# A change to a kernel

A Trainium2 kernel in raw Bass. Each change is traced through the code before it is run; then its result is given, and at the end why.

## The inputs

From the reference program:

~~~python
kernel_name = 'mk_flamingo_gated_d2_seqx_r4_493b93'
~~~

The reference program's inputs, by name, type and shape:

~~~text
x: float32 [4, 512, 512]
ctx_2048: float32 [4, 512, 512]
g_xattn: float32 [2]
g_ffn: float32 [2]
L0_xattn_wq: float32 [512, 512]
L0_xattn_bq: float32 [512]
L0_xattn_wkv: float32 [1024, 512]
L0_xattn_bkv: float32 [1024]
L0_xattn_wp: float32 [512, 512]
L0_xattn_bp: float32 [512]
L0_ffn_gate_w: float32 [512, 8]
L0_ffn_w1: float32 [8, 512, 448]
L0_ffn_w2: float32 [8, 448, 512]
L0_ffn_w3: float32 [8, 512, 448]
L0_ffn_sw1: float32 [512, 448]
L0_ffn_sw2: float32 [448, 512]
L0_ffn_sw3: float32 [512, 448]
L0_ffn_expert_bias: float32 [8]
L1_xattn_ln_w: float32 [512]
L1_xattn_ln_b: float32 [512]
L1_xattn_wq: float32 [2048, 512]
L1_xattn_wq_scale: float32 []
L1_xattn_q_in_scale: float32 [512]
L1_xattn_wqx: float32 [2048, 512]
L1_xattn_wqx_scale: float32 []
L1_xattn_qx_in_scale: float32 [512]
L1_xattn_wk: float32 [1024, 512]
L1_xattn_wk_scale: float32 []
L1_xattn_k_in_scale: float32 [512]
L1_xattn_wv: float32 [1024, 512]
L1_xattn_wv_scale: float32 []
L1_xattn_v_in_scale: float32 [512]
L1_xattn_w_kv_x: float32 [2048, 512]
L1_xattn_qln_w: float32 [128]
L1_xattn_qln_b: float32 [128]
L1_xattn_kln_w: float32 [128]
L1_xattn_kln_b: float32 [128]
L1_xattn_qxln_w: float32 [128]
L1_xattn_qxln_b: float32 [128]
L1_xattn_kxln_w: float32 [128]
L1_xattn_kxln_b: float32 [128]
L1_xattn_wproj: float32 [512, 4096]
L1_xattn_proj_w_scale: float32 []
L1_xattn_proj_in_scale: float32 []
L1_xattn_proj_smooth: float32 [4096]
L1_ffn_w_gate_up: float32 [2816, 512]
L1_ffn_w_down: float32 [512, 1408]
L1_ffn_norm_weight: float32 [512]
~~~

## The kernel

This version passes the check below. Parts that the changes do not touch are left out, as marked.

~~~python
import concourse.bass as bass
from concourse import mybir
from contextlib import ExitStack
F32 = mybir.dt.float32
F32R = mybir.dt.float32r
BF16 = mybir.dt.bfloat16
I32 = mybir.dt.int32
U32 = mybir.dt.uint32
U16 = mybir.dt.uint16
ALU = mybir.AluOpType
ACT = mybir.ActivationFunctionType
AX = mybir.AxisListType.X
P = 128
B, S, D = 4, 512, 512
T = B * S
NT = T // P
KT = D // P
# ... lines 18 to 20 left out
def wait(eng, sem, value):
    if not (isinstance(value, int) and value <= 0):
# ... lines 23 to 47 left out
class Links:
    def __init__(self, eng, sem, item, per_item):
        self.eng, self.sem, self.base, self.per_item, self.k = eng, sem, item * per_item, per_item, 0
# ... lines 51 to 56 left out
class Flag:
    def __init__(self, sem, per_item, depth):
        self.sem, self.per_item, self.depth = sem, per_item, depth
    def done(self, n):
        return (n + self.depth + 1) * self.per_item
    def past(self, n, k):
        assert k <= self.depth
        return (n + self.depth + 1 - k) * self.per_item
    def part(self, n, k):
        return (n + self.depth) * self.per_item + k + 1
    def free(self, n):
        return self.past(n, 2)
class Mem:
    def __init__(self, nc, tag):
        self.nc, self.tag, self.ctx, self.flags, self.sems, self.high, self.waited = (
            nc, tag, ExitStack(), [], [], [], None)
    def __enter__(self):
        return self
    def __exit__(self, *a):
        self.ctx.__exit__(*a)
        if a[0] is None and self.sems:
            self.nc.clear_and_free_semaphores(self.sems)
            self.nc.all_engine_barrier()
    def sb(self, name, shape, dt=F32):
        return self.ctx.enter_context(self.nc.sbuf_tensor(f"{self.tag}_{name}", shape, dt))
    def ps(self, name, shape, dt=F32):
        return self.ctx.enter_context(self.nc.psum_tensor(f"{self.tag}_{name}", shape, dt))
    def sem(self, name):
        self.sems.append(self.nc.alloc_semaphore(f"{self.tag}_{name}"))
        return self.sems[-1]
    def flag(self, name, per_item=1, depth=2):
        self.flags.append(Flag(self.sem(name), per_item, depth))
        return self.flags[-1]
    def store_sems(self, name):
        sems = [self.sem(f"{name}{j}") for j in range(2)]
        self.high += sems
        return sems
    def wait_apart(self, eng):
        if self.waited is None:
            self.waited = self.sem("waited")
        eng.sem_inc(self.waited, 1)
    def start_flags(self, eng):
        for f in self.flags:
            eng.sem_inc(f.sem, f.depth * f.per_item)
        for sem in self.high:
            eng.sem_inc(sem, 16)
    def block(self):
        return self.ctx.enter_context(self.nc.Block())
def constants(nc, g, t):
    with Mem(nc, "const") as m:
        s_zero, s_load, s_exp = m.sem("zero"), m.sem("load"), m.sem("expdone")
        raw = m.sb("raw", [P, 4])
        with nc.Block() as block:
# ... lines 110 to 123 left out
            @block.scalar
            def _(act):
                act.wait_ge(s_load, 32)
                nc.scalar.activation(g["tanh_gates"][:], raw[:], ACT.Tanh).then_inc(s_exp, 1)
# ... lines 128 to 134 stand in the diff
        C = m.sb("ctxT", [P, 4, KT, P])
        Chi = m.sb("ctx_hi", [P, 2, KT, S], F32R)
        Clo = m.sb("ctx_lo", [P, 2, KT, S], F32R)
        wkv_raw = m.sb("wkv_raw", [P, KT, 2 * D])
        whi = m.sb("wkv_hi", [P, KT, 2 * D], F32R)
# ... lines 140 to 148 stand in the diff
        bv = m.sb("bias_v", [P, D])
        bk = m.sb("bias_k", [P, KT])
        st = m.sb("bnstat", [P, 6])
        mv = m.sb("meanvar", [P, 2, 2])
# ... lines 153 to 158 left out
        inv = m.sb("inv", [P, 1])
        q2 = m.sb("q2", [P, D])
        hint = m.sb("hint", [P, 2, D], BF16)
        hT = m.sb("hT", [P, 2, KT, P], BF16)
# ... lines 163 to 168 stand in the diff
        Kh = m.sb("kT_hi", [P, 2, S], F32R)
        Kl = m.sb("kT_lo", [P, 2, S], F32R)
        pT = m.ps("pT", [P, KT, P], BF16)
        pQ = m.ps("pQ", [P, D])
        pK = [m.ps(f"pK{j}", [P, S]) for j in range(2)]
        pV = [m.ps(f"pV{j}", [P, D]) for j in range(2)]
        pTq = [m.ps(f"pTq{j}", [P, KT, P]) for j in range(2)]
        x_in = [m.sem(f"x_in{j}") for j in range(3)]
        c_in = [m.sem(f"c_in{j}") for j in range(4)]
        wkv_in = [m.sem(f"wkv_in{j}") for j in range(KT)]
# ... lines 179 to 185 stand in the diff
            m.sem(s) for s in ("tr", "hT", "q_mm", "qa", "q_rows", "tq", "qhi", "qlo"))
# ... lines 187 to 193 stand in the diff
        block = m.block()
        @block.sync
        def _(sp):
            def load_x(n):
# ... lines 198 to 204 left out
            def store_v(n):
                sp.wait_ge(vlo_done, n + 1)
                sp.dma_start(t["v0"][n * P:(n + 1) * P, :],
                             Vp[:, n % 2].bitcast(F32).rearrange("p h w c -> p (h w c)")).then_inc(v_stored[n % 2], 16)
            def store_k(n):
                b, j = divmod(n, BT)
                sp.wait_ge(klo_done, n + 1)
                for part, tile in ((0, Kh), (1, Kl)):
                    sp.dma_start(t["qk0"][1, part, j * P:(j + 1) * P, b * S:(b + 1) * S],
                                 tile[:, n % 2].bitcast(F32)).then_inc(k_stored[n % 2], 16)
            def store_q(n):
                b, j = divmod(n, BT)
                if j == BT - 1:
                    sp.wait_ge(qlo_done, n + 1)
                    for part, tile in ((0, Qh), (1, Ql)):
                        sp.dma_start(t["qk0"][0, part, :, b * S:(b + 1) * S].rearrange("(k p) t -> p k t", p=P),
                                     tile[:, b % 2].bitcast(F32)).then_inc(q_stored[b % 2], 16)
# ... lines 222 to 230 left out
            sp.dma_start(bk[:], t["bkv0"][0:D].rearrange("(k p) -> p k", p=P),
                         allow_slow_non_contiguous=True).then_inc(bk_in, 16)
# ... lines 233 to 236 left out
            sp.dma_start(t["sw0"][0].rearrange("(k p) -> p k", p=P), wscale[:, 0:KT],
                         allow_slow_non_contiguous=True).then_inc(sw_out, 16)
            sp.wait_ge(sw_out, 16)
            sp.dma_start(swq[:], t["sw0"][0, :].partition_broadcast(P)).then_inc(swq_in, 16)
            sp.dma_start(wraw[:, KT:], t["wp0"].rearrange("(k p) c -> p k c", p=P)).then_inc(wp_in, 16)
            for s in range(2, NT + 7):
                if s + 1 < NT:
                    load_x(s + 1)
                if s + 2 < NT:
                    load_ctx(s + 2)
                if 0 <= s - 3 < NT:
                    store_v(s - 3)
# ... lines 249 to 264 stand in the diff
                b, j = divmod(n, BT)
                pool.wait_ge(chi_done, n + 1)
                cols = slice(j * P, (j + 1) * P)
                nc.gpsimd.tensor_tensor(Clo[:, b % 2, :, cols], C[:, n % 4], Chi[:, b % 2, :, cols],
# ... lines 269 to 281 left out
            def v_lo(n):
                r = n % 2
                pool.wait_ge(vhi_done, n + 1)
                nc.gpsimd.tensor_tensor(Vp[:, r, :, 1], Vt[:, r].rearrange("p (h c) -> p h c", c=DH0),
# ... lines 286 to 294 left out
        def _(act):
            def ctx_hi(n):
                b, j = divmod(n, BT)
                act.wait_ge(c_in[n % 4], 16 * (n // 4 + 1))
                if j == 0 and b >= 2:
                    act.wait_ge(k_mm, BT * (b - 1))
                    act.wait_ge(v_mm, BT * (b - 1))
# ... lines 302 to 305 left out
            def w_copy(k):
                act.wait_ge(w_tr, k + 1)
                nc.scalar.copy(wT[k // KT][:, k % KT], pT[:].rearrange("p k t -> p (k t)")).then_inc(w_copied, 1)
# ... lines 309 to 320 left out
            def q_hi(n):
                b, j = divmod(n, BT)
                act.wait_ge(tq_done, n + 1)
                if j == 0 and b >= 2:
                    act.wait_ge(q_stored[b % 2], 32 * (b // 2))
                nc.scalar.mul(Qh[:, b % 2, :, j * P:(j + 1) * P], pTq[n % 2][:], DH0 ** -0.5).then_inc(qhi_done, 1)
            def k_hi(n):
                b, j = divmod(n, BT)
# ... lines 329 to 331 left out
                if n >= 2:
                    act.wait_ge(k_stored[n % 2], 32 * (n // 2))
                nc.scalar.activation(Kh[:, n % 2], pK[n % 2][:], ACT.Identity, bias=bk[:, j:j + 1]).then_inc(khi_done, 1)
            def v_hi(n):
                r = n % 2
                act.wait_ge(v_rows, n + 1)
                if n >= 2:
                    act.wait_ge(v_stored[r], 16 * (n // 2))
                nc.scalar.copy(Vp[:, r, :, 0], Vt[:, r].rearrange("p (h c) -> p h c", c=DH0)).then_inc(vhi_done, 1)
            for s in range(NT + 5):
# ... lines 342 to 358 left out
                if WP_AT + KT < s <= WP_AT + 2 * KT:
                    w_copy(KT + s - WP_AT - KT - 1)
        @block.vector
        def _(dve):
            v = nc.vector
            def weight_quant(o, count, links, in_sem):
                cols = slice(o, o + count)
# ... lines 366 to 369 left out
                v.tensor_scalar(wscale[:, cols], wmax[:, cols], 1.0 / INT8, 1e-8, ALU.mult, ALU.max).then_inc(w_link, 1)
                dve.wait_ge(w_link, links + 2)
                v.reciprocal(winv[:, cols], wscale[:, cols]).then_inc(w_link, 1)
# ... lines 373 to 416 left out
            def scale_q(n):
                c = n % 4
                dve.wait_ge(q_mm, n + 1)
                if n == 0:
                    dve.wait_ge(swq_in, 16)
# ... lines 422 to 429 left out
            def k_lo(n):
                j = n % BT
# ... lines 432 to 434 left out
            def q_lo(n):
                b, j = divmod(n, BT)
                cols = slice(j * P, (j + 1) * P)
                dve.wait_ge(qhi_done, n + 1)
                v.scalar_tensor_tensor(out=Ql[:, b % 2, :, cols], in0=pTq[n % 2][:], scalar=DH0 ** -0.5,
                                       in1=Qh[:, b % 2, :, cols], op0=ALU.mult, op1=ALU.subtract).then_inc(qlo_done, 1)
            for s in range(NT + 5):
# ... lines 442 to 464 left out
                if s == 1:
                    weight_quant(0, KT, 0, wq_in).then_inc(wint_done, 1)
                if WP_AT <= s < WP_AT + KT:
                    o = s - WP_AT
                    last = weight_quant(KT + o, 1, 5 * (o + 1), wp_in)
                    if o == KT - 1:
                        last.then_inc(wint_done, 1)
        @block.tensor
        def _(pe):
            def products_v(n):
                b, j = divmod(n, BT)
                tok = slice(j * P, (j + 1) * P)
# ... lines 477 to 481 left out
                for k in range(KT):
                    for x, w in ((Chi, whi), (Chi, wlo), (Clo, whi)):
                        last = nc.tensor.matmul(pV[n % 2][:], x[:, b % 2, k, tok], w[:, k, D:2 * D],
# ... lines 485 to 487 left out
            def products_k(n):
                b, j = divmod(n, BT)
                cols = slice(j * P, (j + 1) * P)
                pe.wait_ge(clo_done, BT * (b + 1))
# ... lines 492 to 499 left out
            def products_q(n):
                pe.wait_ge(hT_done, n + 1)
                if n == 0:
                    pe.wait_ge(w_copied, KT)
                if n >= 1:
                    pe.wait_ge(qa_done, n)
                for k in range(KT):
                    last = nc.tensor.matmul(pQ[:], hT[:, n % 2, k], wT[0][:, k], start=(k == 0), stop=(k == KT - 1))
                last.then_inc(q_mm, 1)
            def h_transpose(n):
# ... lines 510 to 512 left out
                if n >= WP_AT + KT:
                    pe.wait_ge(w_copied, min(2 * KT, n - WP_AT + 1))
# ... lines 515 to 524 left out
            def w_transpose(k, copies):
                pe.wait_ge(wint_done, 1 + k // KT)
                pe.wait_ge(hT_done, copies)
                if k:
                    pe.wait_ge(w_copied, k)
# ... lines 530 to 533 left out
            for s in range(NT + 4):
                if 0 <= s - 1 < NT:
                    products_v(s - 1)
                if s in (1, 2):
                    for k in (2 * s - 2, 2 * s - 1):
                        pe.wait_ge(wint_done, 1)
                        if k:
                            pe.wait_ge(w_copied, k)
# ... lines 542 to 544 left out
                if s == 2:
                    pe.wait_ge(w_copied, KT)
# ... lines 547 to 549 left out
                    products_k(s - 4)
                if 0 <= s - 2 < NT:
                    h_transpose(s - 2)
                if WP_AT + KT < s <= WP_AT + 2 * KT:
# ... lines 554 to 561 stand in the diff
    N = NG * UN
    with Mem(nc, "b") as m:
        Qs = m.sb("q_stack", [P, 2, HG0, S], F32R)
        Ks = m.sb("k_stack", [P, 2, HG0, S], F32R)
        V = m.sb("v", [P, 2, QT, 2 * P], F32R)
        Pr = m.sb("probs", [P, 4, S])
        PTh = m.sb("probsT_hi", [P, HG0, QT, S], F32R)
        PTl = m.sb("probsT_lo", [P, HG0, QT, S], F32R)
        Os = m.sb("oT", [2 * DH0, 2, S])
        osum = m.sb("o_sum", [P, 2, QT, DH0])
        O = m.sb("o", [P, 2, QT, P])
        nmax = m.sb("neg_max", [P, 4])
        rsum = m.sb("rowsum", [P, HG0, QT])
        rinv = m.sb("rowsum_inv", [P, 2, QT])
        pS = [m.ps(f"scores{j}", [P, S]) for j in range(SB)]
        pT = [m.ps(f"pT{j}", [P, QT, P]) for j in range(TB)]
        pO = m.ps("pO", [2 * DH0, S])
        pR = m.ps("pR", [P, QT, 2 * DH0])
        qk_in = [m.sem("qk_in0"), m.sem("qk_in1")]
        v_in = [m.sem("v_in0"), m.sem("v_in1")]
        o_out = m.store_sems("o_out")
        dve_link = m.sem("dve_link")
        s_done, nmax_done, tr_done = m.flag("scores"), m.flag("nmax"), m.flag("tr", depth=4)
        exp_done, hi_done, lo_done, o_mm = m.flag("exp", depth=6), m.flag("hi"), m.flag("lo", depth=6), m.flag("o_mm", depth=16)
        oT_done, oTr_done, o_done = m.flag("oT"), m.flag("oTr"), m.flag("o_done", depth=4)
        QK_LOADS = 8
# ... lines 588 to 590 left out
        block = m.block()
        def where(i, r):
            n = i * 2 + r
            return n // (H0 // HG0) * S, n % (H0 // HG0) * P
# ... lines 595 to 609 stand in the diff
            def store(i, r):
                n = i * 2 + r
                tok, ch = where(i, r)
                sp.wait_ge(o_done.sem, o_done.depth + (n + 1) * HG0)
                sp.dma_start(t["o0"][bass.ds(tok, S), bass.ds(ch, P)].rearrange("(k p) c -> p k c", p=P),
                             O[:, r]).then_inc(o_out[r], 16)
# ... lines 616 to 621 stand in the diff
        def _(pool):
            nc.gpsimd.memset(Z[:], 0.0).then_inc(zeroed, 1)
# ... lines 624 to 630 stand in the diff
        def _(pe):
# ... lines 632 to 639 stand in the diff
            def transposes(i, r):
                n = i * 2 * UN + r
                pe.wait_ge(exp_done.sem, exp_done.done(n))
                pe.wait_ge(lo_done.sem, lo_done.past(n, reuse(r, TB, 2 * UN)))
# ... lines 644 to 646 left out
            def values(i, r):
                n, nh = i * 2 * UN + r, i * 2 * HG0 + r // QT
                gb, h, k = place(r)
# ... lines 650 to 652 left out
                if r % UN == 0:
                    pe.wait_ge(v_in[gb], i * 16 + 16)
                vT = V[:, gb, k, bass.ts(h, 2 * DH0)]
# ... lines 656 to 658 left out
            def o_transposes(i, r):
                nh = i * 2 * HG0 + r // QT
                gb, h, q = place(r)
# ... lines 662 to 666 left out
                for k in range(QT):
                    last = nc.tensor.transpose(pR[:, k], Os[:, h % 2, bass.ts(k, P)],
                                               g["ident"][0:2 * DH0, 0:2 * DH0])
# ... lines 670 to 672 left out
        def _(act):
            def exps(i, r):
                n, nh = i * 2 * UN + r, i * 2 * HG0 + r // QT
                gb, h, q = place(r)
# ... lines 677 to 682 left out
            def high(i, r):
                n = i * 2 * UN + r
                gb, h, q = place(r)
                act.wait_ge(tr_done.sem, tr_done.done(n))
                if q == 0:
                    wait(act, o_mm.sem, o_mm.past(n - (HG0 - 1) * QT, 1))
                nc.scalar.copy(PTh[:, h, :, bass.ts(q, P)], pT[r % TB][:]).then_inc(hi_done.sem, 1)
            def o_copy(i, r):
                n, nh = i * 2 * UN + r, i * 2 * HG0 + r // QT
                gb, h, q = place(r)
# ... lines 693 to 699 left out
        def _(dve):
            def maxima(i, r):
                n = i * 2 * UN + r
                dve.wait_ge(s_done.sem, s_done.done(n))
# ... lines 704 to 706 left out
            def low(i, r):
                n = i * 2 * UN + r
                gb, h, q = place(r)
# ... lines 710 to 712 left out
            def normalise(i, r):
                nh = i * 2 * HG0 + r // QT
                gb, h, q = place(r)
# ... lines 716 to 723 left out
                if h == 0:
                    dve.wait_ge(o_out[gb], 16 + i * 16)
                nc.vector.tensor_tensor(O[:, gb, :, h * DH0:(h + 1) * DH0], osum[:, h % 2],
                                        rinv[:, h % 2].unsqueeze(2).to_broadcast([P, QT, DH0]),
# ... lines 728 to 736 left out
def l0_output(nc, g, t):
# ... lines 738 to 749 left out
    with Mem(nc, "c") as m:
        wpT = m.sb("wpT", [P, KT, D], BF16)
# ... lines 752 to 793 left out
        before = m.sb("before", [P, NT, E0, E0])
# ... lines 795 to 812 left out
        slot = m.sb("slot", [P, NT, E0])
# ... lines 814 to 854 left out
        def _(sp):
# ... lines 856 to 872 left out
            sp.dma_start(swp[:], t["sw0"][1, :].partition_broadcast(P)).then_inc(c_in, 16)
            sp.dma_start(bp[:], t["bp0"].partition_broadcast(P)).then_inc(c_in, 16)
            load(0)
            sp.dma_start(wpT[:], t["wp0T"].rearrange("(k p) c -> p k c", p=P)).then_inc(c_in, 16)
# ... lines 877 to 899 left out
        def _(pool):
# ... lines 901 to 905 left out
            def rstd_of(n):
                c = slice(n, n + 1)
# ... lines 908 to 1008 left out
        def _(dve):
# ... lines 1010 to 1015 left out
            def quant(n):
                c = slice(n % 4, n % 4 + 1)
# ... lines 1018 to 1029 left out
            def residual(n):
                c = slice(n % 4, n % 4 + 1)
# ... lines 1032 to 1097 left out
            def places():
# ... lines 1099 to 1119 left out
                link(v.tensor_tensor(slot[:], pre[:], base[:, 0:NT], ALU.add))
                link(v.tensor_tensor(paired[:], slot[:], wide(limit[:]), ALU.is_lt))
                link(v.tensor_tensor(paired[:], paired[:], wide(ps[:]), ALU.mult))
                link(v.tensor_tensor(slot[:], slot[:], wide(ss[:]), ALU.add))
                link(v.tensor_tensor(slot[:], slot[:], paired[:], ALU.add))
                for c in range(TOPK):
                    v.tensor_tensor(sel[:, c], pick[:, c], slot[:], ALU.mult)
# ... lines 1127 to 1189 left out
        def _(pe):
# ... lines 1191 to 1198 left out
            def project(n):
# ... lines 1200 to 1202 left out
                for k in range(KT):
                    last = nc.tensor.matmul(pY[:], oT[:, n % 2, k], wpT[:, k], start=(k == 0), stop=(k == KT - 1))
# ... lines 1205 to 1524 left out
Q_, K_, V_, SLOTS = 0, 2 * BR1, 3 * BR1, 4 * BR1
OPERANDS = (K_, Q_, Q_ + 1, K_ + 1, Q_ + 2, Q_ + 3, V_, V_ + 1)
# ... lines 1527 to 1538 left out
def combine_norm(nc, g, t, carry):
# ... lines 1540 to 1545 left out
    CHUNKS_AT = (0, 0, 0, 1, 1, 1, 1, 1, 1, 1, 2, 1, 2, 1, 2, 1)
# ... lines 1547 to 1550 left out
    def chunks_at(r):
        if not 0 <= r < NT:
            return ()
        first = sum(CHUNKS_AT[:r])
        return range(first, first + CHUNKS_AT[r])
    with Mem(nc, "f") as m:
# ... lines 1557 to 1603 left out
        v_stored, k_stored, xq_stored = carry.vx_stored, carry.kx_stored, carry.xq_stored
# ... lines 1605 to 1611 left out
        wT = t["w_qkv"].rearrange("(k p) c -> p k c", p=P)
        xq = t["xq"].rearrange("v (k p) t -> k p v t", p=P)
        @block.sync
        def _(sp):
            def load_w(q):
# ... lines 1617 to 1622 left out
                sp.dma_start(Wr[:, q % 4], wT[:, k, cg * CG:(cg + 1) * CG]).then_inc(w_in[q % 4], 16)
# ... lines 1624 to 1634 left out
            def store_v(r, h):
                sp.wait_ge(v_copied, 2 * r + h + 1)
                sp.dma_start(t["v1"][1, r * P:(r + 1) * P, h * CG:(h + 1) * CG], Vo[:, h]).then_inc(v_stored[h], 16)
            def store_k(r, h):
                sp.wait_ge(ko_done, 2 * r + h + 1)
                at = (GROUPS[2 + h] - 2) * CG
                sp.dma_start(t["lnT"][at:at + CG, r * P:(r + 1) * P].rearrange("(h p) t -> p h t", p=P),
                             Ko[:, h]).then_inc(k_stored[h], 16)
# ... lines 1643 to 1649 left out
            sp.dma_start(lnw[:], t["ln_w"].rearrange("(k p) -> p k", p=P), allow_slow_non_contiguous=True).then_inc(c_in, 16)
            sp.dma_start(lnb[:], t["ln_b"].rearrange("(k p) -> p k", p=P), allow_slow_non_contiguous=True).then_inc(c_in, 16)
            sp.dma_start(ins[:], t["in_scales"].rearrange("v (k p) -> p v k", p=P), allow_slow_non_contiguous=True).then_inc(c_in, 16)
            sp.dma_start(klw[:], t["head_ln_w"][3:4, :].rearrange("v p -> p v"), allow_slow_non_contiguous=True).then_inc(kl_in, 16)
            sp.dma_start(klb[:], t["head_ln_b"][3:4, :].rearrange("v p -> p v"), allow_slow_non_contiguous=True).then_inc(kl_in, 16)
# ... lines 1655 to 1658 left out
            for r in range(NT + 2):
# ... lines 1660 to 1679 left out
                if r == 3:
                    sp.wait_ge(w_centred, 2 * KT)
                    sp.dma_start(Wr[:], wT[:, :, 0:CG]).then_inc(carry.w_in, 16)
# ... lines 1683 to 1740 left out
        def _(act):
            def w_high(q):
                if q < 2 * KT:
                    act.wait_ge(w_in[q % 4], 16 * (q // 4 + 1))
                    src = Wr[:, q % 4]
                else:
                    act.wait_ge(w_centred, q - 2 * KT + 1)
                    src = W2[:, q % 2]
                nc.scalar.copy(Wh[:, q // KT, q % KT], src).then_inc(w_hi, 1)
# ... lines 1750 to 1760 left out
            def v_copy(r, h):
                i = 2 * r + h
                act.wait_ge(v_mm, i + 1)
                if r >= 1:
                    act.wait_ge(v_stored[h], 16 * r)
                nc.scalar.copy(Vo[:, h], pV[h][:]).then_inc(v_copied, 1)
            def affine(r, h):
                i = 2 * r + h
                act.wait_ge(kt_done, i + 1)
                if r >= 1:
                    act.wait_ge(k_stored[h], 16 * r)
# ... lines 1772 to 1976 left out
def l1_projections(nc, g, t, carry):
# ... lines 1978 to 1982 left out
    with Mem(nc, "g") as m:
# ... lines 1984 to 2004 left out
        stored, v_stored = m.store_sems("stored"), m.store_sems("v_stored")
# ... lines 2006 to 2016 left out
        def _(sp):
            m.start_flags(sp)
            carry.start_flags(sp)
            def w_load(cg):
                sp.wait_ge(w_scaled.sem, w_scaled.past(cg, 1))
                sp.dma_start(Wr[:], t["w_qkv"].rearrange("(k p) c -> p k c", p=P)[:, :, bass.ds(cg * CG, CG)]).then_inc(w_in, 16)
# ... lines 2023 to 2041 left out
            def store_v(seg, i, r):
                if seg not in NORM:
                    n = item(seg, i, r)
                    sp.wait_ge(vc.sem, vc.done(n))
                    sp.dma_start(t["v1"][0, bass.ts(r, P), bass.ds((i - FIRST_CG[seg]) * CG, CG)],
                                 Vo[:, r % 2]).then_inc(v_stored[r % 2], 16)
            def next_operands(seg, i, r):
                if last(i) and r in (3, 5):
                    if r == 3:
                        for h in range(2):
                            sp.wait_ge(stored[h], 16 + 16 * sum(COUNTS[k] for k in NORM) // 2)
                            sp.wait_ge(v_stored[h], 16 + 16 * NT // 2)
                    load_group(sp, t, carry, (r - 3) // 2, (r - 3) // 2)
            segments(sp, COUNTS, NT, [(store, 6), (store_v, 2), (loads, 0), (next_operands, 0)], straight_end=NT)
            for r in range(2):
                sp.wait_ge(stored[r], 16 + 16 * sum(COUNTS[k] for k in NORM) // 2)
                sp.wait_ge(v_stored[r], 16 + 16 * COUNTS[3] // 2)
        @block.tensor
        def _(pe):
            def products(seg, i, r):
                n = item(seg, i, r)
                first = isinstance(i, int) and i == 0
# ... lines 2064 to 2094 left out
        def _(act):
            def scale(cg, k):
                act.wait_ge(w_in, cg * 16 + 16)
                act.wait_ge(w_centred.sem, w_centred.part(cg, k - 2))
                nc.scalar.activation(W1[:, k % 2], Wr[:, k], ACT.Identity,
                                     scale=fac[:, k, bass.ds(cg, 1)]).then_inc(w_scaled.sem, 1)
            def hi(cg, k):
                act.wait_ge(w_centred.sem, w_centred.part(cg, k))
                wait(act, mm.sem, (cg - 1) * NT + mm.depth)
# ... lines 2104 to 2112 left out
            def squares(seg, i, r):
# ... lines 2114 to 2118 left out
                else:
                    act.wait_ge(v_stored[r % 2], 16 + n // 2 * 16)
# ... lines 2121 to 2130 left out
            def next_hi(seg, i, r):
                if last(i) and r >= NT // 2:
                    k = r - NT // 2
                    slot = OPERANDS[k]
                    act.wait_ge(carry.raw_in[0], LOADS * 16)
                    nc.scalar.copy(carry.hi[0][:, slot], carry.raw[:, 0, slot]).then_inc(carry.op_hi.sem, 1)
# ... lines 2137 to 2179 left out
        def _(pool):
# ... lines 2181 to 2200 left out
            def next_lo(seg, i, r):
                if last(i) and r >= NT // 2:
                    k = r - NT // 2
                    slot = OPERANDS[k]
# ... lines 2205 to 2210 left out
def l1_attention(nc, g, t, carry):
    QT = S // P
    BR = 2
    UN = BR * HPG * QT
# ... lines 2215 to 2218 left out
    with Mem(nc, "h") as m:
# ... lines 2220 to 2238 left out
        s_done, nmax_done, exp_done, rinv_done, norm_done, tr_done, hi_done, lo_done, o_mm = (
# ... lines 2240 to 2248 left out
        def split_of(i, r):
            j, odd = divmod(r % UN, 2)
            gb = r // UN
# ... lines 2252 to 2256 left out
        def _(sp):
            m.start_flags(sp)
            sp.dma_start(smooth[:], t["smooth"].rearrange("(k p) -> p k", p=P), allow_slow_non_contiguous=True).then_inc(c_in, 16)
# ... lines 2260 to 2264 left out
            def store(i, r):
                gb, br, h, q = place(r)
                if q != QT - 1:
                    return
                nh, n = i * 2 * HU + r // QT, i * 2 + gb
                sp.wait_ge(o_done.sem, o_done.done(nh))
                row = ((n % G1) * HPG + br * H1 + h) * DH1
                sp.dma_start(t["cat"][bass.ds(row, P), bass.ds(n // G1 * S, S)], Out[:, nh % 2 if isinstance(nh, int) else h]
# ... lines 2273 to 2277 left out
        def _(pe):
            def scores(i, r):
                n = i * 2 * UN + r
                gb, br, h, q = place(r)
                if r % UN == 0:
                    pe.wait_ge(op_lo.sem, op_lo.part(i * 2 + gb, 5))
                pe.wait_ge(exp_done.sem, exp_done.free(n))
                lhs, rhs, tok = Q_ + br * HPG + h, K_ + br, bass.ts(q, P)
                nc.tensor.matmul(pS[r % 2][:], Hi[gb][:, lhs, tok], Hi[gb][:, rhs], start=True, stop=False)
                nc.tensor.matmul(pS[r % 2][:], Hi[gb][:, lhs, tok], Lo[:, gb, rhs], start=False, stop=False)
                nc.tensor.matmul(pS[r % 2][:], Lo[:, gb, lhs, tok], Hi[gb][:, rhs], start=False,
                                 stop=True).then_inc(s_done.sem, 1)
# ... lines 2290 to 2296 left out
            def values(i, r):
                n, nh = i * 2 * UN + r, i * 2 * HU + r // QT
                gb, br, h, k = place(r)
                if r % UN == 0:
                    pe.wait_ge(op_lo.sem, op_lo.done(i * 2 + gb))
# ... lines 2302 to 2304 left out
                vh, vl = Hi[gb][:, V_ + br, bass.ts(k, P)], Lo[:, gb, V_ + br, bass.ts(k, P)]
# ... lines 2306 to 2309 left out
        def buffers_free(eng, n, k):
            if k == 0:
                wait(eng, s_done.sem, s_done.depth + (n - 1) * UN)
            if k == 6:
                wait(eng, o_mm.sem, o_mm.depth + (n - 1) * UN)
        @block.scalar
        def _(act):
            def operand_hi(n, gb, slot, k):
                wait(act, raw_in[gb], ((n - gb) // 2 + 1) * LOADS * 16)
                buffers_free(act, n, k)
                nc.scalar.copy(Hi[gb][:, slot], Raw[:, gb, slot]).then_inc(op_hi.sem, 1)
# ... lines 2321 to 2330 left out
            def high(i, r):
                n = i * 2 * UN + r
                gb, br, h, q = place(r)
# ... lines 2334 to 2337 left out
            def o_scale(i, r):
                n, nh = i * 2 * UN + r, i * 2 * HU + r // QT
                gb, br, h, q = place(r)
                if q != QT - 1:
                    return
                if isinstance(n, int) and n < QT:
# ... lines 2344 to 2346 left out
                nc.scalar.activation(Yb[:, h], pO[h][:], ACT.Identity,
                                     scale=sminv[:, bass.ds((i * 2 + gb) % G1 * HPG + (br * H1 + h), 1)]).then_inc(o_scaled.sem, 1)
            pipeline(act, N, 2 * UN, [(high, 5), (exps, 1), (operands, 0), (o_scale, 10)])
        @block.vector
        def _(dve):
# ... lines 2352 to 2356 left out
            def maxima(i, r):
                n = i * 2 * UN + r
                dve.wait_ge(s_done.sem, s_done.done(n))
# ... lines 2360 to 2367 left out
            def low(i, r):
                n = i * 2 * UN + r
                gb, br, h, q = place(r)
# ... lines 2371 to 2373 left out
            def head_end(fn):
                def at(i, r):
                    gb, br, h, q = place(r)
# ... lines 2377 to 2405 left out
        def _(pool):
            def operand_lo(n, gb, slot, k):
                pool.wait_ge(op_hi.sem, op_hi.part(n, k))
                buffers_free(pool, n, k)
                nc.gpsimd.tensor_tensor(Lo[:, gb, slot], Raw[:, gb, slot], Hi[gb][:, slot],
# ... lines 2411 to 2426 left out
def l1_output_and_ffn(nc, g, t):
    with Mem(nc, "k") as m:
        X3 = m.sb("x3", [P, NT, D])
        MV = m.sb("meanvar", [P, NT, 2])
        with Mem(nc, "k1") as m1:
            l1_output(nc, g, t, m1, X3, MV)
        with Mem(nc, "k2") as m2:
            l1_ffn(nc, g, t, m2, X3, MV)
def l1_output(nc, g, t, m, X3, MV):
# ... lines 2436 to 2460 left out
    s_in, s_done, x_in = m.sem("s_in"), m.sem("s_done"), m.sem("x_in")
# ... lines 2462 to 2468 left out
    def _(sp):
# ... lines 2470 to 2472 left out
        def load(seg, i, r):
# ... lines 2474 to 2476 left out
            sp.dma_start(Cb[:, r], t["cat"][bass.ds(k * P, P), seg * HT * P:(seg + 1) * HT * P]).then_inc(c_in[r], 16)
            if seg == 0:
                sp.wait_ge(w_lo.sem, w_lo.past(n, 4))
                sp.dma_start(Wr[:, r], t["wprojT"][bass.ds(k * P, P), :]).then_inc(w_in[r], 16)
            if isinstance(n, int) and n == CK * 3 // 4:
                sp.dma_start(X3[:], t["x2"].rearrange("(n p) d -> p n d", p=P)).then_inc(x_in, 16)
        segments(sp, [CK, CK], U, [(load, 0)], straight_end=CK // 2)
# ... lines 2484 to 2492 left out
    def _(pe):
        def products(half, i, r, first=False, last=False):
# ... lines 2495 to 2498 left out
            k = bass.ds(n - half * CK, 1)
            for j in range(HT):
                if first and half == 1:
                    pe.wait_ge(x3_done.sem, x3_done.done(j))
                lhsT = Ct[:, r % 2, bass.ts(j, P)]
                nc.tensor.matmul(pA[j][:], lhsT, Wh[:, k].rearrange("p a d -> p (a d)"), start=first, stop=False)
# ... lines 2505 to 2508 left out
        for half in range(2):
            base = half * CK // U
            for r in range(U):
                products(half, base, r, first=(r == 0))
# ... lines 2513 to 2518 left out
    def _(dve):
        v = nc.vector
        def high(i, r):
            n = i * U + r
            dve.wait_ge(w_in[r], i * 16 + 16)
            v.tensor_copy(Wh[:, bass.ds(n, 1)].rearrange("p a d -> p (a d)"), Wr[:, r]).then_inc(w_hi.sem, 1)
        dve.wait_ge(s_in, 32)
        v.tensor_tensor(gs[:, 0:1], sc[:, 0:1], sc[:, 1:2], ALU.mult).then_inc(s_done, 1)
        dve.wait_ge(s_done, 1)
        v.tensor_tensor(gs[:, 1:2], gs[:, 0:1], g["tanh_gates"][:, 1:2], ALU.mult).then_inc(s_done, 1)
# ... lines 2529 to 2538 left out
        dve.wait_ge(s_done, 2)
# ... lines 2540 to 2577 left out
    def _(pool):
        def low(i, r):
            n = i * U + r
            k = bass.ds(n, 1)
# ... lines 2582 to 2598 left out
        for part in range(NP + 1):
# ... lines 2600 to 2608 left out
def l1_ffn(nc, g, t, m, X3, MV):
# ... lines 2610 to 2663 left out
    def _(sp):
# ... lines 2665 to 2669 left out
        def store(n, b):
            sp.wait_ge(x4d.sem, x4d.done(n))
            sp.dma_start(t["out"][bass.ds(n * P, P), :], X4[:, b]).then_inc(stored[b], 16)
# ... lines 2673 to 2713 left out
    def _(act):
        def hT_copy(n, b):
            act.wait_ge(tr1.sem, tr1.done(n))
            act.wait_ge(gu.sem, gu.depth + (n - 1) * CH if not isinstance(n, int) or n >= 1 else gu.depth)
# ... lines 2718 to 2731 left out
        def centre(n, b):
            act.wait_ge(xb.sem, xb.free(n))
            nc.scalar.activation(Xa[:, b], X3[:, bass.ds(n, 1)].rearrange("p a d -> p (a d)"), ACT.Identity,
                                 bias=sbias[:, 1, bass.ds(n, 1)], scale=srow[:, bass.ds(n, 1)]).then_inc(xa.sem, 1)
# ... lines 2736 to 2738 left out
    def _(dve):
        v = nc.vector
        def scale(n, b):
            c = slice(b, b + 1)
# ... lines 2743 to 2762 left out
        def hidden_scale(n, b):
            c = slice(b, b + 1)
            dve.wait_ge(hd.sem, hd.depth + (n + 1) * CH)
# ... lines 2766 to 2782 left out
        def residual(n, b):
# ... lines 2784 to 2786 left out
            v.scalar_tensor_tensor(out=X4[:, b], in0=pD[:], scalar=fo[:, b:b + 1],
                                   in1=X3[:, bass.ds(n, 1)].rearrange("p a d -> p (a d)"),
# ... lines 2789 to 2794 left out
    def _(pool):
# ... lines 2796 to 2825 left out
        for k, step in enumerate(steps):
# ... lines 2827 to 2830 left out
class Carry:
    def __init__(self, m):
        self.w_raw = m.sb("w_raw", [P, KT, 512])
        self.w_in = m.sem("w_in")
        self.vx_stored, self.kx_stored, self.xq_stored = (
            [m.sem(f"{s}{j}") for j in range(2)] for s in ("vx_stored", "kx_stored", "xq_stored"))
        self.hi_second = m.sb("hi_second", [P, SLOTS, S], F32R)
        self.x_in = [m.sem(f"x_in{j}") for j in range(NT)]
        self.hi = [None, self.hi_second]
        self.m = m
# ... lines 2841 to 2847 left out
    def start_flags(self, eng):
        for f in (self.op_hi, self.op_lo):
            eng.sem_inc(f.sem, f.depth * f.per_item)
def load_group(sp, t, carry, n, rb):
    QT = S // P
    tok, gr = n // G1 * S, n % G1
    for br in range(BR1):
        for base, slot, heads in ((br * H1, Q_ + br * HPG, HPG), (BR1 * H1 + br * G1, K_ + br, 1)):
            row = (gr * heads + base) * DH1
            sp.dma_start(carry.raw[:, rb, slot:slot + heads], t["lnT"][bass.ds(row, heads * DH1), bass.ds(tok, S)]
                         .rearrange("(h p) t -> p h t", p=P)).then_inc(carry.raw_in[rb], 16)
        sp.dma_start(carry.raw[:, rb, V_ + br].rearrange("p (k c) -> p k c", k=QT),
                     t["v1"][br, bass.ds(tok, S), bass.ds(gr * DH1, DH1)]
                     .rearrange("(k p) c -> p k c", p=P)).then_inc(carry.raw_in[rb], 16)
def combine_project_attend(nc, g, t):
    with Mem(nc, "n") as m:
# ... lines 2864 to 2868 left out
def load_kind_constants(sp, g, t, k_in):
    for tile, name, pattern in ((g["kind_scales"], "in_scales", "v (k p) -> p v k"), (g["head_ln_w"], "head_ln_w", "v p -> p v"),
                                (g["head_ln_b"], "head_ln_b", "v p -> p v")):
        sp.dma_start(tile[:], t[name].rearrange(pattern, p=P), allow_slow_non_contiguous=True).then_inc(k_in, 16)
# ... lines 2873 to 2885 left out
    dve.wait_ge(k_done, 8)
def load_x(sp, t, carry, dst, kind, r):
    if kind == 0:
        for h in range(2):
# ... lines 2890 to 2895 stand in the diff
        "ident16": nc.alloc_sbuf_tensor("ident16", [P, P], BF16),
        "neg_half": nc.alloc_sbuf_tensor("neg_half", [P, 16], F32),
        "tanh_gates": nc.alloc_sbuf_tensor("tanh_gates", [P, 4], F32),
        "w_mean": nc.alloc_sbuf_tensor("w_mean", [P, 2], F32),
# ... lines 2900 to 2906 left out
def flamingo(nc, t, out):
    scratch = dict(
        v0=([T, 2 * D], F32),
        qk0=([2, 2, D, T], F32),
        sw0=([2, D], F32), wp0T=([D, D], BF16),
# ... lines 2912 to 2916 left out
        v1=([2, T, G1 * DH1], F32), cat=([2 * H1 * DH1, T], BF16),
        wguq=([D, 2 * F1], BF16), wdq=([F1, D], BF16), abs_totals=([P, 2], F32))
    for name, (shape, dt) in scratch.items():
        t[name] = nc.dram_tensor(name, shape, dt).ap()
# ... lines 2921 to 2928 stand in the diff
    l1_output_and_ffn(nc, g, t)
def layouts(np, a):
    def at(name):
        return np.asarray(a[name])
# ... lines 2933 to 2938 left out
    return dict(
# ... lines 2940 to 2947 left out
        in_scales=np.stack([l1(k + "_in_scale") for k in kinds]),
        w_scales=np.stack([l1("w" + k + "_scale").reshape(()) for k in kinds]),
        head_ln_w=np.stack([l1(k + "ln_w") for k in ("q", "qx", "k", "kx")]),
        head_ln_b=np.stack([l1(k + "ln_b") for k in ("q", "qx", "k", "kx")]),
# ... lines 2952 to 2955 left out
def kernel(**inputs):
# ... lines 2957 to 2968 left out
    return r.results[0]["out_x"].reshape(B, S, D)
~~~

## The check

Each version is built for the chip and then run in the instruction-level simulator with its race detector on. The run must end, and the outputs must be finite and agree with the reference within bounds. A version can fail by a data race, a semaphore race, a deadlock, NaN or inf, wrong values, a read of memory that it has not written, or a refusal by the build. The simulator fills memory that was never written with NaN and refuses most reads of bytes that still belong to an earlier tile.

## Change 1, to the kernel above

~~~diff
--- before.py
+++ after.py
@@ -128,7 +128,7 @@
                 act.wait_ge(s_exp, 1)
 H0, DH0 = 16, 32
 HG0 = P // DH0
-def l0_projections(nc, g, t):
+def l0_projections(nc, g, t, written):
     BT = S // P
     with Mem(nc, "a") as m:
         X = m.sb("x", [P, 3, D])
@@ -140,9 +140,7 @@
         wlo = m.sb("wkv_lo", [P, KT, 2 * D], F32R)
         wraw = m.sb("wq_wp", [P, 2 * KT, D])
         wint = m.sb("wint", [P, 2 * KT, D], BF16)
-        wT = [m.sb("wqT", [P, KT, D], BF16), m.sb("wpT", [P, KT, D], BF16)]
         wmax = m.sb("wmax", [P, 2 * KT])
-        wscale = m.sb("wscale", [P, 2 * KT])
         winv = m.sb("winv", [P, 2 * KT])
         swq = m.sb("swq", [P, D])
         bq = m.sb("bias_q", [P, D])
@@ -163,6 +161,8 @@
         qa = m.sb("qa", [P, D])
         Qt = m.sb("q_rows", [P, 2, D])
         Vt = m.sb("v_rows", [P, 2, D])
+        wT = [m.sb("wqT", [P, KT, D], BF16), m.sb("wpT", [P, KT, D], BF16)]
+        wscale = m.sb("wscale", [P, 2 * KT])
         Vp = m.sb("v_parts", [P, 2, H0, 2, DH0], F32R)
         Qh = m.sb("qT_hi", [P, 2, KT, S], F32R)
         Ql = m.sb("qT_lo", [P, 2, KT, S], F32R)
@@ -179,7 +179,7 @@
         wq_in, wp_in, bk_in, bq_in, bv_in = (m.sem(s) for s in ("wq_in", "wp_in", "bk_in", "bq_in", "bv_in"))
         w_link, wint_done, w_tr, w_copied = m.sem("w_link"), m.sem("wint_done"), m.sem("w_tr"), m.sem("w_copied")
         whi_done, wlo_done = m.sem("whi"), m.sem("wlo")
-        sw_out, swq_in, w_out = m.sem("sw_out"), m.sem("swq_in"), m.sem("w_out")
+        sw_out, swq_in, w_out = m.sem("sw_out"), m.sem("swq_in"), written.w
         mv_done, rstd_done, hn_done, int_done = m.sem("mv"), m.sem("rstd"), m.sem("hn"), m.sem("int")
         st_link, q_link, pool_link = m.sem("st_link"), m.sem("q_link"), m.sem("pool_link")
         tr_done, hT_done, q_mm, qa_done, q_rows, tq_done, qhi_done, qlo_done = (
@@ -187,7 +187,7 @@
         v_mm, v_rows, vhi_done, vlo_done = (m.sem(s) for s in ("v_mm", "v_rows", "vhi", "vlo"))
         k_mm, khi_done, klo_done = (m.sem(s) for s in ("k_mm", "khi", "klo"))
         chi_done, clo_done = m.sem("chi"), m.sem("clo")
-        q_stored, k_stored, v_stored = ([m.sem(f"{s}_stored{j}") for j in range(2)] for s in "qkv")
+        q_stored, k_stored, v_stored = written.q, written.k, written.v
         ctxT = t["ctxT"].rearrange("(k p) t -> p k t", p=P)
         wkvT = t["wkv0T"].rearrange("(k p) c -> p k c", p=P)
         WP_AT = 6
@@ -249,16 +249,12 @@
                 if 0 <= s - 6 < NT:
                     store_k(s - 6)
                     store_q(s - 6)
-            sp.wait_ge(wint_done, 2)
-            sp.dma_start(t["sw0"][1].rearrange("(k p) -> p k", p=P), wscale[:, KT:],
-                         allow_slow_non_contiguous=True).then_inc(w_out, 16)
-            sp.wait_ge(w_copied, 2 * KT)
-            sp.dma_start(t["wp0T"].rearrange("(k p) c -> p k c", p=P), wT[1][:]).then_inc(w_out, 16)
-            sp.wait_ge(w_out, 32)
-            for r in range(2):
-                sp.wait_ge(v_stored[r], 16 * NT // 2)
-                sp.wait_ge(k_stored[r], 32 * NT // 2)
-                sp.wait_ge(q_stored[r], 32 * B // 2)
+                if s == WP_AT + 2 * KT + 2:
+                    sp.wait_ge(wint_done, 2)
+                    sp.dma_start(t["sw0"][1].rearrange("(k p) -> p k", p=P), wscale[:, KT:],
+                                 allow_slow_non_contiguous=True).then_inc(w_out, 16)
+                    sp.wait_ge(w_copied, 2 * KT)
+                    sp.dma_start(t["wp0T"].rearrange("(k p) c -> p k c", p=P), wT[1][:]).then_inc(w_out, 16)
         @block.gpsimd
         def _(pool):
             def ctx_lo(n):
@@ -554,8 +550,8 @@
                     w_transpose(KT + s - WP_AT - KT - 1, s - 1)
                 if 0 <= s - 4 < NT:
                     q_transpose(s - 4)
-def l0_attention(nc, g, t):
-    QT = S // P
+def l0_attention(nc, g, t, written):
+    QT = BT = S // P
     UN = HG0 * QT
     NG = B * H0 // HG0
     SB, TB = 3, 3
@@ -595,15 +591,35 @@
         @block.sync
         def _(sp):
             m.start_flags(sp)
+            def load_stacks(n, r, heads):
+                tok, ch = n // (H0 // HG0) * S, n % (H0 // HG0) * P
+                for w, stack, parts in ((0, Qs, (0, 0, 1, 1)), (1, Ks, (0, 1, 0, 1))):
+                    for slot, part in enumerate(parts):
+                        src = t["qk0"][w, part, bass.ds(ch, P), bass.ds(tok, S)].rearrange("(h p) t -> p h t", p=DH0)
+                        sp.dma_start(stack[slot * DH0:(slot + 1) * DH0, r, heads].bitcast(F32),
+                                     src[:, heads]).then_inc(qk_in[r], 16)
+            def inputs_written(n):
+                if n == 0:
+                    sp.wait_ge(written.q[0], 32)
+                for j in range(2):
+                    if n == 0:
+                        sp.wait_ge(written.k[j], 32 * BT // 2)
+                        sp.wait_ge(written.v[j], 16 * BT // 2)
+                    if n == 1:
+                        sp.wait_ge(written.q[j], 32 * B // 2)
+                        sp.wait_ge(written.k[j], 32 * NT // 2)
+                        sp.wait_ge(written.v[j], 16 * NT // 2)
             def load(i, r):
                 n = i * 2 + r
                 tok, ch = where(i, r)
                 wait(sp, s_done.sem, s_done.depth + (n - 1) * UN)
-                for w, stack, parts in ((0, Qs, (0, 0, 1, 1)), (1, Ks, (0, 1, 0, 1))):
-                    for slot, part in enumerate(parts):
-                        src = t["qk0"][w, part, bass.ds(ch, P), bass.ds(tok, S)]
-                        sp.dma_start(stack[slot * DH0:(slot + 1) * DH0, r].bitcast(F32),
-                                     src.rearrange("(h p) t -> p h t", p=DH0)).then_inc(qk_in[r], 16)
+                if isinstance(n, int) and n < 2:
+                    inputs_written(n)
+                if isinstance(n, int) and n == 0:
+                    load_stacks(n, r, slice(0, 1))
+                    load_stacks(n, r, slice(1, HG0))
+                else:
+                    load_stacks(n, r, slice(0, HG0))
                 wait(sp, o_mm.sem, o_mm.depth + (n - 1) * UN)
                 sp.dma_start(V[:, r].bitcast(F32), t["v0"][bass.ds(tok, S), bass.ds(ch * 2, 2 * P)]
                              .rearrange("(k p) c -> p k c", p=P)).then_inc(v_in[r], 16)
@@ -616,6 +632,7 @@
             pipeline(sp, NG, 2, [(load, 0), (store, 2)])
             for r in range(2):
                 sp.wait_ge(o_out[r], 16 + 16 * NG // 2)
+            sp.wait_ge(written.w, 32)
         def place(r):
             return r // UN, r % UN // QT, r % QT
         @block.gpsimd
@@ -624,7 +641,7 @@
             pool.wait_ge(zeroed, 1)
             rows = t["rows"].rearrange("n d -> (n d)")
             for k in range(NG):
-                pool.wait_ge(s_done.sem, s_done.depth + k * UN)
+                pool.wait_ge(s_done.sem, s_done.depth + max(k * UN, UN // 2))
                 pool.dma_start(rows[k * ZR * D:(k + 1) * ZR * D].rearrange("(p a) -> p a", p=P), Z[:]).then_inc(z_out, 16)
             pool.wait_ge(z_out, 16 * NG)
         @block.tensor
@@ -632,8 +649,11 @@
             def scores(i, r):
                 n = i * 2 * UN + r
                 gb, h, q = place(r)
+                first = isinstance(i, int) and i == 0
                 if r % UN == 0:
-                    pe.wait_ge(qk_in[gb], i * QK_LOADS * 16 + QK_LOADS * 16)
+                    pe.wait_ge(qk_in[gb], (i + 1) * QK_LOADS * 16 + (0 if gb or first else QK_LOADS * 16))
+                if r == QT and first:
+                    pe.wait_ge(qk_in[0], 2 * QK_LOADS * 16)
                 pe.wait_ge(exp_done.sem, exp_done.past(n, reuse(r, SB, 2 * UN)))
                 nc.tensor.matmul(pS[r % SB][:], Qs[:, gb, h, bass.ts(q, P)], Ks[:, gb, h], start=True,
                                  stop=True).then_inc(s_done.sem, 1)
@@ -2890,6 +2910,15 @@
             sp.wait_ge(carry.xq_stored[h], 16 * 2 * (r // (S // P) + 1))
     sp.dma_start(dst.rearrange("p (k c) -> p k c", k=KT).bitcast(F32),
                  t["xq"][kind].rearrange("(k p) t -> p k t", p=P)[:, :, bass.ts(r, P)]).then_inc(carry.x_in[r], 16)
+class FirstOperands:
+    def __init__(self, m):
+        self.q, self.k, self.v = ([m.sem(f"{s}_stored{j}") for j in range(2)] for s in "qkv")
+        self.w = m.sem("w_out")
+def project_attend(nc, g, t):
+    with Mem(nc, "ab") as m:
+        written = FirstOperands(m)
+        l0_projections(nc, g, t, written)
+        l0_attention(nc, g, t, written)
 def globals_(nc):
     return {
         "ident": nc.alloc_sbuf_tensor("ident", [P, P], F32),
@@ -2921,8 +2950,7 @@
     t["out"] = out
     g = globals_(nc)
     constants(nc, g, t)
-    l0_projections(nc, g, t)
-    l0_attention(nc, g, t)
+    project_attend(nc, g, t)
     l0_output(nc, g, t)
     l0_experts(nc, g, t)
     combine_project_attend(nc, g, t)
~~~

### Trace

1. The hunks in order.
 - `l0_projections` takes `written`.
 - `wT` and `wscale` move from the middle of the SBUF list of `a` to just before `Vp`.
 - `w_out` becomes `written.w`, and `q_stored`, `k_stored`, `v_stored` become `written.q/k/v`.
 - The tail of the sync program (stores of `sw0[1]` and `wp0T`, and the final store waits) goes; the two stores move into the loop at `s == WP_AT + 2 * KT + 2`.
 - `l0_attention` takes `written` and defines `BT`.
 - `load` gains `inputs_written` and `load_stacks`; item 0 is loaded in two parts on `qk_in[0]`.
 - A final `sp.wait_ge(written.w, 32)` is added.
 - The zero-fill wait becomes `max(k * UN, UN // 2)`.
 - `scores` gets new thresholds on `qk_in`.
 - `FirstOperands` and `project_attend` hold the seven semaphores in an outer `Mem`.

2. Lifetime of the moved semaphores. `with Mem(nc, "ab") as m` allocates seven semaphores. The inner `a` clears only `self.sems` of its own object, so `written.*` keep their counts into `b`. They are cleared at exit of `ab`, after `b` has run its block. No `sb` is called on `ab`, so SBUF nesting is unchanged. This closes.

3. Are SBUF sources of stores still in flight overwritten by `b`? The removed waits covered `Vp`, `Qh`, `Ql`, `Kh`, `Kl`, `wT[1]` and `wscale`. In the new order, bytes per partition before `wT` in `a` are: X 6144, C 8192, Chi and Clo 32768, wkv_raw, whi and wlo 49152, wraw 16384, wint 8192, wmax and winv 64, swq, bq and bv 6144, small ones about 60, q2, hint and hT 6144, qa 2048, Qt and Vt 8192. That is about 143480, plus lines 153-158.
 The printed tensors of `b` are: Qs and Ks 32768, V 8192, Pr 8192, PTh and PTl 65536, Os 4096, osum 1024, O 4096, small ones 112. That is 124016, plus what lines 588-590 hold (`Z` is not printed). About 19 KB remains before `wT`. If allocation goes in order from the same base, the surviving sources lie above `b`. The size of `Z` is in left-out lines, so this stays open, but the move plainly serves this layout.

4. The moved weight stores: 6 + 8 + 2 = 16, and the loop runs `s` from 2 to 22, so the branch runs once. Can SP block there for ever? `wint_done` reaches 2 through DVE at `s = 9`, and `w_copied` reaches 8 through ScalarE at `s = 14`. By `s = 16` SP has issued every `load_x` (the last is x 15 at s = 14), every printed `load_ctx` call, and stores up to V item 13 and K item 10. The printed ScalarE and PE work through step 14 needs only earlier stores: `v_hi(n)` waits for item n-2. No cycle appears.
 `written.w` gets 16 + 16, waited at 32 by the end of `b` on SP, before `l0_output` reads `sw0[1]` and `wp0T`. This closes.

5. `inputs_written(0)`: q[0] at 32. Batch 0 has two DMAs of 16 on `q_stored[0]`. Batch 2 uses the same semaphore, but its `q_hi` waits for `32 * (b // 2)` = 32 first, so 32 means batch 0. For k, items 0 and 2 give sem 0 a count of 64, and the wait is 32 * 4 // 2 = 64; `k_hi(4)` waits for 64, so item 4 cannot contribute. For v, 16 * 2 = 32, and `v_hi(4)` waits for 32. All are exact counts.
 Item 0 reads tokens 0..511, channels 0..127, and V columns 0..255, all written by batch 0.
 `inputs_written(1)` waits for the totals: q 64, k 256, v 128. q[j] receives two batches of 32 = 64; k[j] eight items of 32; v[j] eight of 16. Every later load follows on SP. That items 0 and 1 are Python integers depends on the left-out `pipeline`, but the zero-or-negative guard in `wait` and the `isinstance` idiom fit a straight first pass.

6. Counts on `qk_in`. Item 0 issues `load_stacks(n, r, slice(0, 1))`, then `load_stacks(n, r, slice(1, HG0))`: 8 + 8 DMAs, all `.then_inc(qk_in[r], 16)`, r = 0, total 256. Item 2 adds 128, giving 384. The threshold for i = 1, gb = 0 is 2 * 128 + 128 = 384. For gb = 1, i = 0 it is 128 and i = 1 it is 256. At r = 4 of the first pass it is 256. As totals these agree.

7. Does a count of 128 name the first eight DMAs? At r = 0, i = 0 the PE does `pe.wait_ge(qk_in[gb], (i + 1) * QK_LOADS * 16 + (0 ...))` = 128, then reads `Qs[:, 0, 0, 0:128]` and `Ks[:, 0, 0]`. SP has no wait between the two `load_stacks` calls, so sixteen DMAs may be in flight on one semaphore whose maximum is 256. Within one group, every DMA must finish for the old wait to pass; here 128 is half the possible sum.
 The Trainium skill's DMA page says each engine's last descriptor adds its own +1, that completion is not FIFO per issuing engine, and that two DMAs in flight sharing one semaphore let a later one's increments fill the count of an earlier one; it asks for one semaphore per in-flight slot. So, for example, engines that run ahead can post increments for head-1..3 DMAs and bring the count to 128, while another engine still owes one for head 0 and part of a 32-partition slot of head 0 is still missing. The same page says HWDGE may post 16 - k at once, which makes early filling easier still.

8. Can another line order the first read? `exp_done.past(...)` concerns score banks, not loads. The wait at `r == QT` for 256 comes after the four score matmuls of head 0. `inputs_written` precedes all sixteen DMAs and orders none among them. So nothing rescues the 128.

9. Did the earlier form have it? The earlier item 0 had eight DMAs and a wait of 128, the full sum. The next user of `qk_in[0]`, item 2, first waits for `s_done` covering item 0's scores (`s_done.depth + (n - 1) * UN` = 2 + 16 for n = 2), so its increments could not reach the wait. The split alone removes that property, and only in the first trip.

10. Remaining places. The zero-fill wait for k = 0 is 2 + 8, reached by eight scores; later values are unchanged. Head slices `src[:, 0:1]` and `src[:, 1:4]` match `stack[..., r, heads]` in shape, [32, 1, 512] and [32, 3, 512]. V's `v_in[0]` has one DMA per item, waited at its full sum. These close.

11. Weighing. The layout in step 3 is likely sound and the store handover is exact. The fault is the partial wait in step 7: the threshold 128 on `qk_in[0]` can be met by different sets of increments from sixteen unordered DMAs. It is met at the first score matmul and exists by structure on every schedule. The consequent unordered read of `Qs` and `Ks` would be a data race, but the ambiguous wait comes first. The forecast is a semaphore race.

Verdict before the run: it fails with a semaphore race (chance of passing: 8 in 100).

### Result

The version failed with a semaphore race.

~~~text
SemaphoreRace: PE (I-2324) waits for semaphore $107 b_qk_in0 >= 128, which can be met by SP (I-2080) (incremented it to 16), SP (I-2081) (incremented it to 32), SP (I-2082) (incremented it to 48), SP (I-2083) (incremented it to 64), SP (I-2084) (incremented it to 80), SP (I-2085) (incremented it to 96), SP (I-2086) (incremented it to 112), SP (I-2087) (incremented it to 128) and also by SP (I-2088) (incremented it to 144), SP (I-2089) (incremented it to 160), SP (I-2090) (incremented it to 176), SP (I-2091) (incremented it to 192), SP (I-2092) (incremented it to 208), SP (I-2093) (incremented it to 224), SP (I-2094) (incremented it to 240), SP (I-2095) (incremented it to 256): on hardware the wait may pass after either.
~~~

## Trying a fix

Step 7 found this fault. The message's `b_qk_in0 >= 128` is the PE wait in `scores` at item 0; I-2080 to I-2087 are the eight head-0 loads, and I-2088 to I-2095 the eight for heads 1 to 3. The two parts need separate semaphores.

~~~diff
--- before.py
+++ after.py
@@ -575,4 +575,5 @@
         pR = m.ps("pR", [P, QT, 2 * DH0])
         qk_in = [m.sem("qk_in0"), m.sem("qk_in1")]
+        qk_first = m.sem("qk_first")
         v_in = [m.sem("v_in0"), m.sem("v_in1")]
         o_out = m.store_sems("o_out")
@@ -592,5 +593,5 @@
         def _(sp):
             m.start_flags(sp)
-            def load_stacks(n, r, heads):
+            def load_stacks(n, r, heads, sem):
                 tok, ch = n // (H0 // HG0) * S, n % (H0 // HG0) * P
                 for w, stack, parts in ((0, Qs, (0, 0, 1, 1)), (1, Ks, (0, 1, 0, 1))):
@@ -598,5 +599,5 @@
                         src = t["qk0"][w, part, bass.ds(ch, P), bass.ds(tok, S)].rearrange("(h p) t -> p h t", p=DH0)
                         sp.dma_start(stack[slot * DH0:(slot + 1) * DH0, r, heads].bitcast(F32),
-                                     src[:, heads]).then_inc(qk_in[r], 16)
+                                     src[:, heads]).then_inc(sem, 16)
             def inputs_written(n):
                 if n == 0:
@@ -617,8 +618,8 @@
                     inputs_written(n)
                 if isinstance(n, int) and n == 0:
-                    load_stacks(n, r, slice(0, 1))
-                    load_stacks(n, r, slice(1, HG0))
+                    load_stacks(n, r, slice(0, 1), qk_first)
+                    load_stacks(n, r, slice(1, HG0), qk_in[r])
                 else:
-                    load_stacks(n, r, slice(0, HG0))
+                    load_stacks(n, r, slice(0, HG0), qk_in[r])
                 wait(sp, o_mm.sem, o_mm.depth + (n - 1) * UN)
                 sp.dma_start(V[:, r].bitcast(F32), t["v0"][bass.ds(tok, S), bass.ds(ch * 2, 2 * P)]
@@ -652,7 +653,7 @@
                 first = isinstance(i, int) and i == 0
                 if r % UN == 0:
-                    pe.wait_ge(qk_in[gb], (i + 1) * QK_LOADS * 16 + (0 if gb or first else QK_LOADS * 16))
+                    pe.wait_ge(qk_first if r == 0 and first else qk_in[gb], i * QK_LOADS * 16 + QK_LOADS * 16)
                 if r == QT and first:
-                    pe.wait_ge(qk_in[0], 2 * QK_LOADS * 16)
+                    pe.wait_ge(qk_in[0], QK_LOADS * 16)
                 pe.wait_ge(exp_done.sem, exp_done.past(n, reuse(r, SB, 2 * UN)))
                 nc.tensor.matmul(pS[r % SB][:], Qs[:, gb, h, bass.ts(q, P)], Ks[:, gb, h], start=True,
~~~

Head 0 now has `qk_first`, whose full sum is the awaited 128. `qk_in[0]` gains 128 per item, and item 2's loads wait for item 0's scores, which follow the wait at `r == QT`. One more semaphore is needed. The main risk is a hidden race: stores from `a` still in flight while `b` writes SBUF, since the size of `Z` is left out. The layout likely keeps them apart, so a pass is likely. Chance of passing: 82 in 100.

The patched version passed the check.

The run confirms the separate semaphore and the new counts together; the patched version was not run on a chip. The patch cures the fault, gives up no overlap and keeps the early start on head 0.

The forecast says item 0's scores "follow the wait at `r == QT`"; the first four precede it, and the other twelve follow. Its view of the space around `Z` was a guess at left-out lines.

## Why change 1 failed

The rule is on the Trainium skill's DMA page: completion is not FIFO per issuing engine, and a later DMA's increments can fill an earlier one's count on a shared semaphore. A wait names its DMAs only if every increment that it does not count is ordered after the wait or after the increments that it counts.

Before the change the same threshold was the full sum: only eight DMAs could reach it, because item 2 first waited on `s_done` for item 0's scores.

A chip could read stale `Qs` or `Ks` for head 0: the page reports such stale reads on trn2. The kernel was not run on a chip.

The trace in hindsight. Step 7 decided it, with steps 8 and 9 showing that nothing else orders the loads and what the earlier form had.

One side remark in step 7 states the page's rule rightly but does not apply to these loads: "HWDGE may post 16 - k at once, which makes early filling easier still". Each load's slowest dim is 32 on both sides, so k = 16 and 16 - k is 0. The independent engine completions suffice: engines that run ahead can post increments for heads 1 to 3 while another engine still owes one for head 0.

Steps 3, 4 and 5 leaned on left-out lines: the size of `Z`, ScalarE's schedule and `pipeline`. The patched version keeps the moved buffers, the weight stores in the loop and the `written` waits, so its pass shows no fault there in the simulator. The byte sums recount correctly, and so do the counts 64, 256, 128 and 384 of the failing version; in the patched version item 2's wait on `qk_in[0]` is 256 in place of 384.

To carry over. When a group of DMAs on one semaphore is split so that compute can start on the first part, check for each wait that every increment it does not count is ordered after the wait or after the increments it counts; without such an order, a partial sum does not name the first-issued DMAs.
